# Weight-rounding steps moved from ScalarE to VectorE, and the first-pass score matmuls gated tile by tile

A Trainium2 kernel in raw Bass, reviewed for correctness before it was run.

## The reference

~~~python
import numpy as np
import jax
import jax.numpy as jnp
def _softmax(x, axis=-1):
    return jax.nn.softmax(x, axis=axis)
def _gelu(x):
    return jax.nn.gelu(x, approximate=True)
def _silu(x):
    return jax.nn.silu(x)
def _sigmoid(x):
    return jax.nn.sigmoid(x)
def _layernorm(x, axis=-1, eps=1e-05):
    m = jnp.mean(x, axis=axis, keepdims=True)
    v = jnp.var(x, axis=axis, keepdims=True)
    return (x - m) / jnp.sqrt(v + eps)
def _scatter_add(tgt, idx, src, axis=0):
    return tgt.at[idx].add(src)
def _segment_sum(src, seg, n):
    return jax.ops.segment_sum(src, seg, n)
kernel_name = 'mk_seq_preln_d1_jaxref_r8_70b0e6'
def setup_inputs(seed: int=0):
    np.random.seed(seed)
    _w = jnp.asarray
    def _L0_attn_setup():
        import jax, jax.numpy as jnp
        import numpy as np
        B, S, E = (2, 256, 256)
        H = 16
        D = E // H
        def _rope(x):
            s, d = (x.shape[1], x.shape[3])
            pos = jnp.arange(s, dtype=jnp.float32)[:, None]
            theta = jnp.repeat(-jnp.arange(0, d, 2, dtype=jnp.float32) / d, 2)
            theta = jnp.power(10000.0, theta)
            angles = pos * theta[None, :]
            cos = jnp.cos(angles)[None, :, None, :]
            sin = jnp.sin(angles)[None, :, None, :]
            x_shift = jnp.stack((-x[..., 1::2], x[..., ::2]), axis=-1).reshape(x.shape)
            return x * cos + x_shift * sin
        key = jax.random.key(seed)
        ks = jax.random.split(key, 9)
        sc = 1.0 / np.sqrt(E)
        return {'x': jax.random.normal(ks[0], (B, S, E), jnp.float32), 'Wq': jax.random.normal(ks[1], (E, E), jnp.float32) * sc, 'bq': jax.random.normal(ks[2], (E,), jnp.float32) * 0.01, 'Wk': jax.random.normal(ks[3], (E, E), jnp.float32) * sc, 'bk': jax.random.normal(ks[4], (E,), jnp.float32) * 0.01, 'Wv': jax.random.normal(ks[5], (E, E), jnp.float32) * sc, 'bv': jax.random.normal(ks[6], (E,), jnp.float32) * 0.01, 'Wo': jax.random.normal(ks[7], (E, E), jnp.float32) * sc, 'bo': jax.random.normal(ks[8], (E,), jnp.float32) * 0.01}
    _L0_attn_in = _L0_attn_setup()
    def _L0_ffn_setup():
        import jax, jax.numpy as jnp
        import numpy as np
        B, S, H, I = (1, 64, 256, 768)
        def _quantized_matmul(x, w, scale):
            wq = w.astype(jnp.float8_e4m3fn).astype(x.dtype)
            y = jnp.einsum('bsi,io->bso', x, wq)
            return y * scale
        key = jax.random.key(seed)
        ks = jax.random.split(key, 7)
        return {'x': jax.random.normal(ks[0], (B, S, H), dtype=jnp.float32), 'gate_w': jax.random.normal(ks[1], (H, I), dtype=jnp.float32) * 0.02, 'up_w': jax.random.normal(ks[2], (H, I), dtype=jnp.float32) * 0.02, 'down_w': jax.random.normal(ks[3], (I, H), dtype=jnp.float32) * 0.02, 'gate_scale': jax.random.uniform(ks[4], (I,), dtype=jnp.float32, minval=0.5, maxval=1.5), 'up_scale': jax.random.uniform(ks[5], (I,), dtype=jnp.float32, minval=0.5, maxval=1.5), 'down_scale': jax.random.uniform(ks[6], (H,), dtype=jnp.float32, minval=0.5, maxval=1.5)}
    _L0_ffn_in = _L0_ffn_setup()
    _d = {'L0_attn_x': _L0_attn_in['x'], 'L0_attn_Wq': _L0_attn_in['Wq'], 'L0_attn_bq': _L0_attn_in['bq'], 'L0_attn_Wk': _L0_attn_in['Wk'], 'L0_attn_bk': _L0_attn_in['bk'], 'L0_attn_Wv': _L0_attn_in['Wv'], 'L0_attn_bv': _L0_attn_in['bv'], 'L0_attn_Wo': _L0_attn_in['Wo'], 'L0_attn_bo': _L0_attn_in['bo'], 'L0_ffn_gate_w': _L0_ffn_in['gate_w'], 'L0_ffn_up_w': _L0_ffn_in['up_w'], 'L0_ffn_down_w': _L0_ffn_in['down_w'], 'L0_ffn_gate_scale': _L0_ffn_in['gate_scale'], 'L0_ffn_up_scale': _L0_ffn_in['up_scale'], 'L0_ffn_down_scale': _L0_ffn_in['down_scale']}
    _x0 = _d['L0_attn_x']
    _d['L0_attn_x'] = jax.random.normal(jax.random.fold_in(jax.random.key(seed), 1), (1, 1024, 256), dtype=_x0.dtype)
    del _x0
    return _d
def reference(L0_attn_x, L0_attn_Wq, L0_attn_bq, L0_attn_Wk, L0_attn_bk, L0_attn_Wv, L0_attn_bv, L0_attn_Wo, L0_attn_bo, L0_ffn_gate_w, L0_ffn_up_w, L0_ffn_down_w, L0_ffn_gate_scale, L0_ffn_up_scale, L0_ffn_down_scale):
    def _L0_attn_ref(x, Wq, bq, Wk, bk, Wv, bv, Wo, bo):
        import jax, jax.numpy as jnp
        import numpy as np
        B, S, E = (2, 256, 256)
        H = 16
        D = E // H
        def _rope(x):
            s, d = (x.shape[1], x.shape[3])
            pos = jnp.arange(s, dtype=jnp.float32)[:, None]
            theta = jnp.repeat(-jnp.arange(0, d, 2, dtype=jnp.float32) / d, 2)
            theta = jnp.power(10000.0, theta)
            angles = pos * theta[None, :]
            cos = jnp.cos(angles)[None, :, None, :]
            sin = jnp.sin(angles)[None, :, None, :]
            x_shift = jnp.stack((-x[..., 1::2], x[..., ::2]), axis=-1).reshape(x.shape)
            return x * cos + x_shift * sin
        b, s, e = x.shape
        xq = (jnp.einsum('bse,fe->bsf', x, Wq) + bq).reshape(b, s, H, D)
        xk = (jnp.einsum('bse,fe->bsf', x, Wk) + bk).reshape(b, s, H, D)
        xv = (jnp.einsum('bse,fe->bsf', x, Wv) + bv).reshape(b, s, H, D)
        xq = _rope(xq)
        xk = _rope(xk)
        scores = jnp.einsum('bqhd,bkhd->bhqk', xq, xk) / jnp.sqrt(jnp.float32(D))
        causal = jnp.triu(jnp.ones((s, s), bool), k=1)
        scores = jnp.where(causal[None, None], -jnp.inf, scores)
        attn = jax.nn.softmax(scores, axis=-1)
        out = jnp.einsum('bhqk,bkhd->bqhd', attn, xv).reshape(b, s, e)
        return jnp.einsum('bse,fe->bsf', out, Wo) + bo
    def _L0_ffn_ref(x, gate_w, up_w, down_w, gate_scale, up_scale, down_scale):
        import jax, jax.numpy as jnp
        import numpy as np
        B, S, H, I = (1, 64, 256, 768)
        def _quantized_matmul(x, w, scale):
            wq = w.astype(jnp.float8_e4m3fn).astype(x.dtype)
            y = jnp.einsum('bsi,io->bso', x, wq)
            return y * scale
        gate = jax.nn.silu(_quantized_matmul(x, gate_w, gate_scale))
        up = _quantized_matmul(x, up_w, up_scale)
        fuse = gate * up
        return _quantized_matmul(fuse, down_w, down_scale)
    x = L0_attn_x
    x = x + _L0_attn_ref(_layernorm(x, axis=-1), L0_attn_Wq, L0_attn_bq, L0_attn_Wk, L0_attn_bk, L0_attn_Wv, L0_attn_bv, L0_attn_Wo, L0_attn_bo)
    x = x + _L0_ffn_ref(_layernorm(x, axis=-1), L0_ffn_gate_w, L0_ffn_up_w, L0_ffn_down_w, L0_ffn_gate_scale, L0_ffn_up_scale, L0_ffn_down_scale)
    return x
_drawn_inputs = setup_inputs
def setup_inputs(seed=0):
    import zlib
    import numpy as np
    out = dict(_drawn_inputs(seed))
    spreads = {}
    factors = {'L0_attn_bq': 33.177,
     'L0_attn_bk': 31.291,
     'L0_attn_bv': 5.721,
     'L0_attn_bo': 5.959,
     'L0_ffn_gate_scale': 5.342,
     'L0_ffn_up_scale': 6.194,
     'L0_ffn_down_scale': 6.024}
    for name, (base, spread) in spreads.items():
        noise = np.random.default_rng([zlib.crc32(name.encode()), seed]).standard_normal(out[name].shape)
        drawn = base * np.exp(spread * noise) if base else spread * noise
        out[name] = jnp.asarray(drawn.astype(out[name].dtype))
    for name, factor in factors.items():
        out[name] = (out[name] * factor).astype(out[name].dtype)
    return out
~~~

## The kernel before

This version passed the check below.

Parts that the change does not touch are left out, as marked.

~~~python
import numpy as np
import concourse.bass as bass
from concourse import mybir
from concourse.alu_op_type import AluOpType as ALU
from contextlib import ExitStack
P = 128
PATIENCE = {}
FAVOUR = {
}
STACKS_BY_DVE = [4 * t for t in range(8)]
COS_BY_DVE = []
SPREAD_BY_DVE = []
WARM_UP = {("turn_w", 0): 8, ("turn_xn", 1): 3, ("qk", 0): 2}
FAR = []
MAX_AHEAD = 3
ROUND_AT = 60000.0
SECOND_PASS = list(range(8))
class Plan:
    HOP, HOP_TO_PE = 200.0, 290.0
    HOP_SAME = 80.0
    def __init__(self, patience, favour):
        self.steps, self.last = {}, {}
# ... lines 23 to 138 left out
def plan_steps(T, TC, NG, FK, C, work, weight_pieces):
# ... lines 140 to 142 left out
    NC = T // TC
# ... lines 144 to 158 left out
    for t in range(T):
        p.add(("stats", t), "vector", 335.0, [("x_in", t), at("mean", t - 2)])
        p.add(("mean", t), "vector", 80.0, [("stats", t), at("xn", t - 2)])
        p.add(("eps", t), "vector", 65.0, [("mean", t)])
        p.add(("power", t), "gpsimd", 464.0, [("eps", t)])
        p.add(("xn", t), "vector", 323.0, [("power", t), at("turn_xn", t - 2)])
        p.add(("bo", t), "gpsimd", 687.0, [("xn", t), ("bo_in", 0)])
        p.add(("turn_xn", t), "tensor", 220.0, [("xn", t)], banks=1)
        p.add(("xn_copy", t), "scalar", 264.0, [("turn_xn", t), at("v", t - 4)], frees=("turn_xn", t))
        p.add(("qk", t), "tensor", 1710.0, [("xn_copy", t), ("w_copy", 1)], banks=1)
        p.add(("bias", t), "vector", 600.0, [("qk", t), at("rope", t - 2), ("bias_in", 0)], frees=("qk", t))
        p.add(("v", t), "tensor", 860.0, [("qk", t), ("w_copy", 2)], banks=1)
        p.add(("bias_v", t), "vector", 335.0, [("v", t), ("bias_in", 1)], frees=("v", t))
        cos_dve = t in COS_BY_DVE
        if cos_dve:
            p.add(("rope_cos", t), "vector", 600.0, [("bias", t), ("rope_in", 0), at("rope_sum", t - 2)])
        p.add(("rope", t), "gpsimd", 1700.0 if cos_dve else 2830.0, [("bias", t), ("rope_in", 0), at("rope_sum", t - 2)])
        p.add(("rope_sum", t), "vector", 600.0, [("rope", t), ("rope_cos", t) if cos_dve else None, at("rest", t - 2)])
        spread = t in SPREAD_BY_DVE
# ... lines 178 to 180 left out
            p.add(("spread", t), "vector", 400.0, [("p1", t)])
        p.add(("p2", t), "scalar", 960.0, [("rest", t)])
        p.add(("p3", t), "gpsimd", 1200.0, [("p2", t)])
        for b in range(4):
            n = 4 * t + b
            p.add(("turn_stack", n), "tensor", 450.0, [("p3", t), ("spread", t) if spread else None, at("turn_stack", n - 1)], banks=1)
            if n in STACKS_BY_DVE:
                p.add(("stack_dve", n), "vector", 600.0, [("turn_stack", n)], frees=("turn_stack", n))
            else:
                p.add(("stack_act", n), "scalar", 904.0, [("turn_stack", n)], frees=("turn_stack", n))
    N = len(weight_pieces)
    p.add(("rounding_begins", 0), "clock", ROUND_AT)
    for n in range(N):
        p.add(("raw", n), "sync", 100.0, [at("rounded", n - 2), ("rounding_begins", 0)], late=2500.0)
        p.add(("exponent", n), "vector", 240.0, [("raw", n), at("round", n - 2)])
        p.add(("magic", n), "scalar", 900.0, [("exponent", n)])
        p.add(("round", n), "gpsimd", 1780.0, [("magic", n)])
        p.add(("check", n), "scalar", 900.0, [("round", n), at("rounded", n - 1)])
        p.add(("rounded", n), "gpsimd", 841.0, [("check", n)])
    for u, (c, g) in enumerate(units):
        stacks = [by_stack(n) for n in range(4 * TC * (c + 1))]
        for m, (_, _, _, w, _) in enumerate(pieces[u]):
            n = first_piece[u] + m
            p.add(("max", u, m), "tensor", w / 2.4 + 3.0,
                  [*stacks, flat(pieces, first_piece, n - 1, "max"),
                   flat(pieces, first_piece, n - MAX_AHEAD, "taken")], banks=1)
            p.add(("taken", u, m), "vector", w / 0.96 + 70.0, [("max", u, m), at("neg", u - 2)], frees=("max", u, m))
        for n in range(first_far[u], first_far[u + 1]):
            p.add(("far", n), "tensor", 430.0, stacks, banks=2)
            p.add(("far_taken", n), "vector", 1132.0, [("far", n), at("neg", u - 2)], frees=("far", n))
        p.add(("neg", u), "vector", 520.0, [("taken", u, len(pieces[u]) - 1), at("far_taken", first_far[u + 1] - 1),
                                            at("shift", u - 2)])
        p.add(("shift", u), "tensor", 150.0, [("neg", u)], banks=1)
        p.add(("shift_copy", u), "scalar", 478.0, [("shift", u), at("shift_in", u - 2)], frees=("shift", u))
        p.add(("shift_in", u), "sync", 200.0, [("shift_copy", u)], late=2300.0)
    for v, u in enumerate(SECOND_PASS):
        c, g = units[u]
        for m, (j, pair, q0) in enumerate(exps[v]):
            e, n = first_exp[v] + m, first_pv[v] + j
            p.add(("score", v, m), "tensor", 2 * (C - q0) / 2.4 + 6.0,
                  [("shift_in", u), flat(exps, first_exp, e - 1, "score"),
                   flat(exps, first_exp, e - 2, "exp")], banks=2)
            p.add(("exp", v, m), "scalar", 2 * (C - q0) / 1.2 + 51.0,
                  [("score", v, m), flat([e[::2] for e in exps], first_pv, n - 2, "pv")], frees=("score", v, m))
            if pair == 1:
                if j >= TC * c:
                    p.add(("mask", v, j), "gpsimd", 600.0, [("exp", v, m)])
                p.add(("pv", v, j), "tensor", 940.0 * (C - q0) / C,
                      [("exp", v, m), ("mask", v, j) if j >= TC * c else None,
                       ("bias_v", TC * (c + 1) - 1), ("o_copy", v - 1) if v and j == 0 else None],
                      banks=1 if j == 0 else 0)
        p.add(("o_copy", v), "scalar", 478.0, [("pv", v, exps[v][-1][0]), at("turn_o", v - 2)], frees=("pv", v, 0))
# ... lines 233 to 249 left out
    for n in range(FK * NC):
# ... lines 251 to 256 left out
        p.add(("fh", n), "scalar", 520.0, [("fuse", n), at("down", n - 2)])
        p.add(("fl", n), "gpsimd", 1225.0, [("fh", n)])
        p.add(("down", n), "tensor", 900.0, [("fl", n), at("scaled", 2 * c - 1) if it == 0 else None],
              banks=2 if it == 0 else 0)
    for c in range(NC):
        for b in range(2):
            k = 2 * c + b
            p.add(("scaled", k), "vector", 600.0, [("down", FK * (c + 1) - 1), at("out", k - 2)],
                  frees=("down", FK * c) if b else None)
            p.add(("out", k), "gpsimd", 1225.0, [("scaled", k), at("store", k - 2)])
            p.add(("store", k), "sync", 100.0, [("out", k)], late=2300.0)
    return p.solve()
def chunk_done(units, c):
    return max(v for v, u in enumerate(SECOND_PASS) if units[u][0] == c) + 1
def flat(lists, first, n, kind):
    if n < 0:
        return None
    u = max(i for i in range(len(lists)) if first[i] <= n)
    if kind == "pv":
        return (kind, u, n - first[u])
    return (kind, u, n - first[u])
def build(nc, x, Wq, bq, Wk, bk, Wv, bv, Wo, bo, gate_w, up_w, down_w, gate_scale, up_scale,
          down_scale, cos_t, sin_t, causal, ident, out):
    fp32, bf16, fp32r, i32 = mybir.dt.float32, mybir.dt.bfloat16, mybir.dt.float32r, mybir.dt.int32
    ACT = mybir.ActivationFunctionType
    AX = mybir.AxisListType
    S, E = x.shape[1], x.shape[2]
    H, D = 16, 16
    F = gate_w.shape[1]
    T = S // P
    EK = E // P
    FK = F // P
    C = 512
    NC = S // C
    TC = C // P
    G = 4
    NG = H // G
    LEAST = 2.0 ** -6
    MAGIC = 1.5 * 2.0 ** 20
    SCALE = 1.0 / float(np.sqrt(D))
    STACK = 6 * D
    ROWS = STACK + 2
    X_LOADS = [(0, 1), (1, 2), (2, 4), (4, T)]
    P1_BLOCKS = (slice(0, 3), slice(1, 6, 2))
    P2_BLOCKS = (slice(3, 5), slice(0, 5, 4))
    P3_BLOCKS = (slice(5, 6), slice(2, 3))
    P1_FIRST, P1_OTHERS = (slice(0, 1), slice(1, 2)), (slice(1, 3), slice(3, 6, 2))
    P2_FIRST = (slice(3, 4), slice(0, 1))
    work = Work(T, TC, NG, G, C)
    units, second, pieces, far, exps = work.units, work.second, work.pieces, work.far, work.exps
    first_piece, first_far, first_exp, first_pv = work.first_piece, work.first_far, work.first_exp, work.first_pv
    WP = 384
    weight_pieces = []
    for m in range(2):
# ... lines 311 to 314 left out
    with ctx:
        def sb(name, shape, dt=fp32, scope=ctx):
            return scope.enter_context(nc.sbuf_tensor(name, shape, dt))
        def sem(name):
            return ctx.enter_context(nc.semaphore(name))
# ... lines 320 to 339 left out
        half_gu = sb("half_gu", [P, FK])
        w_raw = sb("w_raw", [P, 2, WP])
        w_exp = sb("w_exp", [P, 2, WP])
        w_chk = sb("w_chk", [P, WP])
        maxes = sb("maxes", [P, 2, 2, G * TC])
        max_all = sb("max_all", [P, 2, G * TC])
        neg_max = sb("neg_max", [P, 2, TC, 2, G], bf16)
        max_rows = sb("max_rows", [2 * G, 2, C], bf16)
        max_junk = sb("max_junk", [P, 4, C], bf16)
        stats = sb("stats", [P, 2, 6])
        mean_var = sb("mean_var", [P, 2, 2])
        var_eps = sb("var_eps", [P, 2, 1])
        rstd = sb("rstd", [P, 2, 1])
        stats2 = sb("stats2", [P, 2, 6])
        mean_var2 = sb("mean_var2", [P, 2, 2])
        var_eps2 = sb("var_eps2", [P, 2, 1])
        rstd2 = sb("rstd2", [P, 2, 1])
        minus_least = sb("minus_least", [P, 1])
        minus_half = sb("minus_half", [P, 1])
        inv_sum = sb("inv_sum", [P, 2, TC, G])
        loaded = ExitStack()
        w_in = sb("w_in", [P, 4, EK, E], scope=loaded)
        loaded.close()
        attn_s = sb("attn_s", [P, T, E])
        o_sb = sb("o_sb", [P, 2, C])
        early = ExitStack()
        def sa(name, shape, dt=fp32):
            return sb(name, shape, dt, early)
        w_t = sa("w_t", [P, EK, 3 * E])
        bias_bc = sa("bias_bc", [P, 3 * E])
        cos_sb = sa("cos_sb", [P, T, D])
        sin_sb = sa("sin_sb", [P, T, D])
        xn = sa("xn", [P, 2, E])
# ... lines 373 to 391 left out
        ps = ctx.enter_context(nc.psum_tensor("ps", [P, 8, C], fp32))
# ... lines 393 to 400 left out
        warm_set = sem("warm_set")
        half_set, ones_set, v_pads_set, ident_ready = (sem("half_set"), sem("ones_set"), sem("v_pads_set"),
                                                       sem("ident_ready"))
        w_turned, w_copied = sem("w_turned"), sem("w_copied")
        stats_ready, mean_ready, stats2_ready, mean2_ready = (sem("stats_ready"), sem("mean_ready"),
                                                              sem("stats2_ready"), sem("mean2_ready"))
        var_ready, rstd_ready, xn_ready, bo_added = sem("var_ready"), sem("rstd_ready"), sem("xn_ready"), sem("bo_added")
        xn_turned, xn_copied, qk_done, v_done = sem("xn_turned"), sem("xn_copied"), sem("qk_done"), sem("v_done")
        qk_biased, v_biased = sem("qk_biased"), sem("v_biased")
        rope_mul, rope_done = sem("rope_mul"), sem("rope_done")
        p1_ready, rest_ready, p2_ready, p3_ready = (sem("p1_ready"), sem("rest_ready"),
                                                    sem("p2_ready"), sem("p3_ready"))
        p1_spread, rope_cos_done, stack_turned = sem("p1_spread"), sem("rope_cos_done"), sem("stack_turned")
        stack_dve, stack_act = sem("stack_dve"), sem("stack_act")
        exponent_ready, magic_ready, piece_cut = sem("exponent_ready"), sem("magic_ready"), sem("piece_cut")
        least_set, above_least, piece_blown_up = sem("least_set"), sem("above_least"), sem("piece_blown_up")
        piece_checked, piece_rounded = sem("piece_checked"), sem("piece_rounded")
        max_scored, max_taken = sem("max_scored"), sem("max_taken")
        far_scored, far_taken = sem("far_scored"), sem("far_taken")
        neg_ready, shift_turned, shift_copied = sem("neg_ready"), sem("shift_turned"), sem("shift_copied")
        scored, exp_done, masked = sem("scored"), sem("exp_done"), sem("masked")
        pv_done, o_copied, o_turned, normed = sem("pv_done"), sem("o_copied"), sem("o_turned"), sem("normed")
        attn_turned, attn_copied = sem("attn_turned"), sem("attn_copied")
        projected, resid_done = sem("projected"), sem("resid_done")
        var2_ready, rstd2_ready, xn2_ready = sem("var2_ready"), sem("rstd2_ready"), sem("xn2_ready")
        xn2_turned, xh_ready, xl_ready = sem("xn2_turned"), sem("xh_ready"), sem("xl_ready")
        gate_done, tanh_done, gated_done = sem("gate_done"), sem("tanh_done"), sem("gated_done")
        up_done, fuse_done = sem("up_done"), sem("fuse_done")
        fh_ready, fl_ready, down_done = sem("fh_ready"), sem("fl_ready"), sem("down_done")
        scaled_done, out_ready = sem("scaled_done"), sem("out_ready")
        dve_step = sem("dve_step")
        block = ctx.enter_context(nc.Block())
        w_dst = [w_gate, w_up, w_down]
        piece_width = [min(WP, w_dst[m].shape[2] - c0) for m, _, c0 in weight_pieces]
        def heads(buf, n, side):
            return buf[:, n % 2, side * E:(side + 1) * E].rearrange("p (h d) -> p h d", d=D)
# ... lines 437 to 442 left out
        def stack_copy(n):
            t, b = divmod(n, 4)
            return ((q_stack, k_stack)[b // 2][0:STACK, 8 * (b % 2):8 * (b % 2) + 8, t * P:(t + 1) * P],
                    ps[0:STACK, banks_of["turn_stack", n][0], :].bitcast(bf16).rearrange("p (h s) -> p h s", h=8))
        def dve_stacks(tiles):
            return len([n for n in STACKS_BY_DVE if n < 4 * tiles])
        def unit_of_far(n):
            return max(u for u in range(len(units)) if first_far[u] <= n)
        @block.sync
        def _(sp):
# ... lines 453 to 484 left out
            for step in order["sync"]:
                kind, n = step
                if kind == "raw":
                    m, kt, c0 = weight_pieces[n]
                    if n >= 2:
                        sp.wait_ge(piece_rounded, n - 1)
                    sp.dma_start(w_raw[:, n % 2, 0:piece_width[n]],
                                 (gate_w, up_w, down_w)[m][kt * P:(kt + 1) * P, c0:c0 + piece_width[n]]
                                 ).then_inc(raw_in[n % 2], 16)
                elif kind == "shift_in":
                    c, g = units[n]
                    sp.wait_ge(shift_copied, n + 1)
                    for p in range(2):
                        sp.dma_start(q_stack[STACK + p:STACK + p + 1, g * G:(g + 1) * G, c * C:(c + 1) * C],
                                     max_rows[p * G:(p + 1) * G, n % 2, :]).then_inc(shift_in[n], 16)
                elif kind == "store":
                    t = 2 * n
                    sp.wait_ge(out_ready, n + 1)
                    sp.dma_start(out[0, t * P:(t + 2) * P, :].rearrange("(t p) e -> p t e", p=P),
                                 out_sb[:, n % 2, :, :]).then_inc(stored[n], 16)
            for s in stored:
                sp.wait_ge(s, 16)
        @block.gpsimd
        def _(pool):
            nc.gpsimd.memset(warm[:, :], 0.0).then_inc(warm_set, 1)
            nc.gpsimd.memset(minus_half[:, :], -0.5).then_inc(half_set, 1)
            nc.gpsimd.memset(minus_least[:, :], -LEAST).then_inc(least_set, 1)
            pool.wait_ge(half_set, 1)
            nc.gpsimd.memset(ones_row[:, :], 1.0).then_inc(ones_set, 1)
            pool.wait_ge(ones_set, 1)
            for step in order["gpsimd"]:
                kind, n = step[:2]
                if kind == "power":
                    pool.wait_ge(var_ready, n + 1)
                    nc.gpsimd.tensor_tensor(rstd[:, n % 2, :], var_eps[:, n % 2, :], minus_half[:, :],
                                            ALU.pow).then_inc(rstd_ready, 1)
                elif kind == "bo":
                    if n == 0:
                        pool.wait_ge(bo_in, 16)
                    pool.wait_ge(xn_ready, n + 1)
                    nc.gpsimd.tensor_tensor(x_sb[:, n, :], x_sb[:, n, :], bo_bc[:, :], ALU.add).then_inc(bo_added, 1)
                elif kind == "rope":
                    if n == 0:
# ... lines 528 to 534 left out
                    if n not in COS_BY_DVE:
                        nc.gpsimd.tensor_tensor(qk_cos[:, n % 2, :].rearrange("p (h d) -> p h d", d=D),
                                                qk[:, n % 2, :].rearrange("p (h d) -> p h d", d=D),
                                                cos_sb[:, n, :].unsqueeze(1).to_broadcast([P, 2 * H, D]), ALU.mult)
                    for a in range(2):
                        last = nc.gpsimd.tensor_tensor(o[:, :, :, a], v[:, :, :, 1 - a],
                                                       s[:, :, a].unsqueeze(1).to_broadcast([P, 2 * H, D // 2]), ALU.mult)
                    last.then_inc(rope_mul, 1)
                elif kind == "p3":
                    pool.wait_ge(p2_ready, n + 1)
                    for side in range(2):
                        last = nc.gpsimd.tensor_tensor(blocks(n, side, P3_BLOCKS), one(rest, n, side),
                                                       blocks(n, side, P2_FIRST), ALU.subtract)
                    last.then_inc(p3_ready, 1)
                elif kind == "round":
                    raw, e = w_raw[:, n % 2, 0:piece_width[n]], w_exp[:, n % 2, 0:piece_width[n]]
                    pool.wait_ge(magic_ready, n + 1)
                    nc.gpsimd.tensor_tensor(raw, raw, e, ALU.add).then_inc(piece_cut, 1)
                    pool.wait_ge(piece_cut, 2 * n + 1)
                    nc.gpsimd.tensor_tensor(raw, raw, e, ALU.subtract).then_inc(piece_cut, 1)
                elif kind == "rounded":
                    m, kt, c0 = weight_pieces[n]
                    w = piece_width[n]
                    pool.wait_ge(piece_checked, n + 1)
                    nc.gpsimd.tensor_tensor(w_dst[m][:, kt, c0:c0 + w], w_raw[:, n % 2, 0:w], w_chk[:, 0:w],
                                            ALU.add).then_inc(piece_rounded, 1)
                elif kind == "mask":
                    v, j = step[1:]
# ... lines 563 to 584 left out
        def _(act):
# ... lines 586 to 591 left out
            for step in order["scalar"]:
# ... lines 593 to 607 left out
                    if n >= 2:
                        act.wait_ge(stack_turned, 4 * (n - 1))
                    for side in range(2):
                        dst = blocks(n, side, P1_FIRST if n in SPREAD_BY_DVE else P1_BLOCKS)
                        last = nc.scalar.copy(dst, spread(one(qk_rot, n, side), dst))
                    last.then_inc(p1_ready, 1)
                elif kind == "p2":
                    act.wait_ge(rest_ready, n + 1)
                    for side in range(2):
                        dst = blocks(n, side, P2_BLOCKS)
                        last = nc.scalar.copy(dst, spread(one(rest, n, side), dst))
                    last.then_inc(p2_ready, 1)
                elif kind == "stack_act":
                    act.wait_ge(stack_turned, n + 1)
                    nc.scalar.copy(*stack_copy(n)).then_inc(stack_act, 1)
                elif kind == "magic":
                    w = piece_width[n]
                    e = w_exp[:, n % 2, 0:w]
                    if n == 0:
                        act.wait_ge(least_set, 1)
                    act.wait_ge(exponent_ready, n + 1)
                    nc.scalar.activation(e, e, ACT.Relu, bias=minus_least[:, :]).then_inc(above_least, 1)
                    act.wait_ge(above_least, n + 1)
                    nc.scalar.activation(e, e, ACT.Copy, bias=MAGIC * LEAST, scale=MAGIC).then_inc(magic_ready, 1)
                elif kind == "check":
                    w = piece_width[n]
                    act.wait_ge(piece_cut, 2 * (n + 1))
                    if n >= 1:
                        act.wait_ge(piece_rounded, n)
                    nc.scalar.activation(w_chk[:, 0:w], w_raw[:, n % 2, 0:w], ACT.Copy,
                                         scale=float(np.finfo(np.float32).max) / 464.0).then_inc(piece_blown_up, 1)
                    act.wait_ge(piece_blown_up, n + 1)
                    nc.scalar.activation(w_chk[:, 0:w], w_chk[:, 0:w], ACT.Copy, scale=0.0).then_inc(piece_checked, 1)
                elif kind == "exp":
                    v, m = step[1:]
                    j, pair, q0 = exps[v][m]
                    k = first_pv[v] + j
                    b0, b1 = banks_of["score", v, m]
                    act.wait_ge(scored, first_exp[v] + m + 1)
                    if k >= 2:
                        act.wait_ge(pv_done, k - 1)
                    nc.scalar.activation(probs[:, k % 2, 2 * pair:2 * pair + 2, q0:C],
                                         ps[:, b0:b1 + 1:b1 - b0, q0:C], ACT.Exp, scale=SCALE).then_inc(exp_done, 1)
                elif kind == "shift_copy":
                    act.wait_ge(shift_turned, n + 1)
                    if n >= 2:
                        act.wait_ge(shift_in[n - 2], 32)
                    nc.scalar.copy(max_rows[:, n % 2, :],
# ... lines 656 to 668 left out
                elif kind == "xh":
                    c, i = divmod(n, TC)
                    act.wait_ge(xn2_turned, n + 1)
                    if c >= 1 and i == 0:
                        act.wait_ge(up_done, FK * c)
                    nc.scalar.copy(xh[:, :, i * P:(i + 1) * P],
                                   ps[:, banks_of["turn_xn2", n][0], 0:EK * P].rearrange("p (k s) -> p k s", k=EK)
                                   ).then_inc(xh_ready, 1)
                elif kind == "tanh":
# ... lines 678 to 681 left out
                    nc.scalar.activation(tanh_sb[:, n % 2, :], ps[:, banks_of["gate", n][0], :], ACT.Tanh,
                                         scale=half_gate[:, it:it + 1]).then_inc(tanh_done, 1)
                elif kind == "fh":
                    act.wait_ge(fuse_done, n + 1)
# ... lines 686 to 689 left out
        def _(dve):
# ... lines 691 to 697 left out
            for step in order["vector"]:
# ... lines 699 to 712 left out
                elif kind == "xn":
# ... lines 714 to 716 left out
                    nc.vector.tensor_scalar(xn[:, n % 2, :], x_sb[:, n, :], mean_var[:, n % 2, 0:1], rstd[:, n % 2, :],
                                            ALU.subtract, ALU.mult).then_inc(xn_ready, 1)
                elif kind == "bias":
                    if n == 0:
# ... lines 721 to 731 left out
                elif kind == "rope_cos":
# ... lines 733 to 737 left out
                    nc.vector.tensor_tensor(qk_cos[:, n % 2, :].rearrange("p (h d) -> p h d", d=D),
                                            qk[:, n % 2, :].rearrange("p (h d) -> p h d", d=D),
                                            cos_sb[:, n, :].unsqueeze(1).to_broadcast([P, 2 * H, D]),
                                            ALU.mult).then_inc(rope_cos_done, 1)
                elif kind == "rope_sum":
                    dve.wait_ge(rope_mul, n + 1)
# ... lines 744 to 757 left out
                elif kind == "spread":
                    dve.wait_ge(p1_ready, n + 1)
                    for side in range(2):
                        dst = blocks(n, side, P1_OTHERS)
                        last = nc.vector.tensor_copy(dst, spread(blocks(n, side, P1_FIRST), dst))
                    last.then_inc(p1_spread, 1)
                elif kind == "stack_dve":
                    dve.wait_ge(stack_turned, n + 1)
                    nc.vector.tensor_copy(*stack_copy(n)).then_inc(stack_dve, 1)
                elif kind == "exponent":
                    w = piece_width[n]
                    dve.wait_ge(raw_in[n % 2], 16 * (n // 2 + 1))
                    if n >= 2:
                        dve.wait_ge(piece_cut, 2 * (n - 1))
                    nc.vector.tensor_scalar(w_exp[:, n % 2, 0:w].bitcast(i32), w_raw[:, n % 2, 0:w].bitcast(i32),
                                            0x7F800000, None, ALU.bitwise_and).then_inc(exponent_ready, 1)
                elif kind == "taken":
                    u, m = step[1:]
                    h, t, k0, w, diagonal = pieces[u][m]
                    k = first_piece[u] + m
                    col = (t % TC) * G + h
                    bank = banks_of["max", u, m][0]
                    if k == 0:
                        dve.wait_ge(mask_in, 16)
                    if m == 0 and u >= 2:
                        dve.wait_ge(neg_ready, u - 1)
                    if k >= 4 and k % 2 == 0:
                        dve.wait_ge(max_taken, k - 2)
                    dve.wait_ge(max_scored, k + 1)
                    if diagonal:
                        nc.vector.tensor_tensor_reduce(
                            out=max_junk[:, k % 4, 0:w], in0=ps[:, bank, 0:w], in1=causal_sb[:, C - w:C],
                            scale=1.0, scalar=-3.0e38, op0=ALU.add, op1=ALU.max,
                            accum_out=maxes[:, u % 2, k0 // C, col:col + 1]).then_inc(max_taken, 1)
                    else:
# ... lines 793 to 803 left out
                elif kind == "neg":
                    c, i = units[n][0], n % 2
                    if first_far[n + 1]:
                        dve.wait_ge(far_taken, first_far[n + 1])
                    dve.wait_ge(max_taken, first_piece[n + 1])
                    top = maxes[:, i, 0, :]
                    if c >= 1:
                        then_wait(nc.vector.tensor_tensor(max_all[:, i, :], maxes[:, i, 0, :], maxes[:, i, 1, :], ALU.max))
                        top = max_all[:, i, :]
                    if n >= 2:
                        dve.wait_ge(shift_turned, n - 1)
                    top = top.rearrange("p (t h) -> p t h", h=G)
                    then_wait(nc.vector.tensor_scalar(neg_max[:, i, :, 0, :], top, -1.0, None, ALU.mult))
                    nc.vector.scalar_tensor_tensor(neg_max[:, i, :, 1, :], top, -1.0, neg_max[:, i, :, 0, :],
                                                   ALU.mult, ALU.subtract).then_inc(neg_ready, 1)
                elif kind == "norm":
                    c, g = second[n]
# ... lines 821 to 823 left out
                    nc.vector.tensor_tensor(attn_s[:, TC * c:TC * (c + 1), g * G * D:(g + 1) * G * D]
                                            .rearrange("p t (h d) -> p t h d", d=D), o[:, :, :, 0:D],
                                            inv_sum[:, n % 2, :, :].unsqueeze(3).to_broadcast([P, TC, G, D]),
                                            ALU.mult).then_inc(normed, 1)
                elif kind == "resid":
                    dve.wait_ge(projected, n + 1)
# ... lines 830 to 845 left out
                elif kind == "xn2":
# ... lines 847 to 849 left out
                    nc.vector.tensor_scalar(xn2[:, n % 2, :], x_sb[:, n, :], mean_var2[:, n % 2, 0:1], rstd2[:, n % 2, :],
                                            ALU.subtract, ALU.mult).then_inc(xn2_ready, 1)
                elif kind == "xl":
                    c, i = divmod(n, TC)
# ... lines 854 to 857 left out
                elif kind == "gated":
# ... lines 859 to 861 left out
                    nc.vector.scalar_tensor_tensor(gated[:, n % 2, :], tanh_sb[:, n % 2, :], 1.0,
                                                   ps[:, banks_of["gate", n][0], :], ALU.add, ALU.mult).then_inc(gated_done, 1)
                elif kind == "fuse":
                    it = n % FK
                    if n == 0:
                        then_wait(nc.vector.tensor_tensor(half_gu[:, :], half_gate[:, :], up_col[:, :], ALU.mult))
                    dve.wait_ge(up_done, n + 1)
                    dve.wait_ge(gated_done, n + 1)
                    if n >= 2:
                        dve.wait_ge(fl_ready, n - 1)
                    nc.vector.scalar_tensor_tensor(fuse[:, n % 2, :], gated[:, n % 2, :], half_gu[:, it:it + 1],
                                                   ps[:, banks_of["up", n][0], :], ALU.mult, ALU.mult).then_inc(fuse_done, 1)
                elif kind == "scaled":
                    c, b = divmod(n, 2)
# ... lines 876 to 878 left out
                    nc.vector.tensor_tensor(scaled[:, b, :, :],
                                            ps[:, banks_of["down", FK * c][b], :].rearrange("p (t e) -> p t e", t=2),
                                            down_bc[:, :].unsqueeze(1).to_broadcast([P, 2, E]), ALU.mult).then_inc(scaled_done, 1)
                if step == ("bias", T - 1):
                    dve.wait_ge(scale_in, 48)
                    then_wait(nc.vector.tensor_scalar(half_gate[:, :], gate_col[:, :], 0.5, None, ALU.mult))
        @block.tensor
        def _(pe):
# ... lines 887 to 902 left out
            for step in order["tensor"]:
# ... lines 904 to 943 left out
                    if n == 0:
                        pe.wait_ge(ident_ready, 1)
                    pe.wait_ge(p3_ready, t + 1)
                    if t in SPREAD_BY_DVE:
                        pe.wait_ge(p1_spread, SPREAD_BY_DVE.index(t) + 1)
                    o = ps[0:STACK, bank[0], :].bitcast(bf16)
                    for h in range(8):
                        last = nc.tensor.transpose(o[:, h * P:(h + 1) * P],
                                                   parts[:, t % 2, 8 * b + h, :, :].rearrange("p b d -> p (b d)"),
                                                   ident_bf[:, :])
                    last.then_inc(stack_turned, 1)
                elif kind == "max":
                    u, m = step[1:]
                    c, g = units[u]
                    h, t, k0, w, _ = pieces[u][m]
                    if m == 0:
                        tiles = TC * (c + 1)
                        if dve_stacks(tiles):
                            pe.wait_ge(stack_dve, dve_stacks(tiles))
                        pe.wait_ge(stack_act, 4 * tiles - dve_stacks(tiles))
                    nc.tensor.matmul(ps[:, bank[0], 0:w], q_stack[0:STACK, g * G + h, t * P:(t + 1) * P],
                                     k_stack[0:STACK, g * G + h, k0:k0 + w], start=True, stop=True).then_inc(max_scored, 1)
                elif kind == "far":
                    u = unit_of_far(n)
                    g = units[u][1]
                    t, pair = far[u][n - first_far[u]]
                    if n == 0:
                        if dve_stacks(T):
                            pe.wait_ge(stack_dve, dve_stacks(T))
                        pe.wait_ge(stack_act, 4 * T - dve_stacks(T))
                    for i in range(2):
                        h = g * G + 2 * pair + i
                        last = nc.tensor.matmul(ps[:, bank[i], :], q_stack[0:STACK, h, t * P:(t + 1) * P],
                                                k_stack[0:STACK, h, 0:C], start=True, stop=True)
                    last.then_inc(far_scored, 1)
# ... lines 979 to 1019 left out
                elif kind == "turn_attn":
                    if n == 0:
                        if dve_stacks(T):
                            pe.wait_ge(stack_dve, dve_stacks(T))
                        pe.wait_ge(stack_act, 4 * T - dve_stacks(T))
                    pe.wait_ge(normed, chunk_done(units, n // TC))
                    for k in range(EK):
# ... lines 1027 to 1041 left out
                elif kind in ("gate", "up"):
# ... lines 1043 to 1046 left out
                    if kind == "gate" and n == 0:
                        pe.wait_ge(piece_rounded, len(weight_pieces))
                    w, done = (w_gate, gate_done) if kind == "gate" else (w_up, up_done)
                    for k in range(EK):
# ... lines 1051 to 1066 left out
_INS = ['L0_attn_x', 'L0_attn_Wq', 'L0_attn_bq', 'L0_attn_Wk', 'L0_attn_bk', 'L0_attn_Wv', 'L0_attn_bv',
        'L0_attn_Wo', 'L0_attn_bo', 'L0_ffn_gate_w', 'L0_ffn_up_w', 'L0_ffn_down_w', 'L0_ffn_gate_scale',
        'L0_ffn_up_scale', 'L0_ffn_down_scale']
def _constants():
    S, D, C = 1024, 16, 512
# ... lines 1072 to 1079 left out
def kernel(**inputs):
# ... lines 1081 to 1084 left out
    for name, a in [(n, inputs[n]) for n in _INS] + list(_constants().items()):
        a = np.ascontiguousarray(a)
        arrays[f"in_{name}_dram"] = a
        args.append(nc.dram_tensor(f"in_{name}_dram", a.shape, mybir.dt.from_np(a.dtype), kind="ExternalInput").ap())
    out = nc.dram_tensor("out_0_dram", (1, 1024, 256), mybir.dt.float32, kind="ExternalOutput").ap()
# ... lines 1090 to 1093 left out
~~~

## The change

The change takes load off ScalarE by computing the rounding constant and the overflow check of the fp8 weight rounding on VectorE, each as one two-operation `tensor_scalar` in place of two activations. It also lets the first-pass maximum matmuls of a query tile start once that tile's q and k stacks and all earlier ones are copied, where they used to wait for the whole 512-row chunk. The planner gets the new engines, costs and dependencies, and the constants and semaphores that only the old activations used are removed.

~~~diff
--- before.py
+++ after.py
@@ -192,18 +192,18 @@
     p.add(("rounding_begins", 0), "clock", ROUND_AT)
     for n in range(N):
         p.add(("raw", n), "sync", 100.0, [at("rounded", n - 2), ("rounding_begins", 0)], late=2500.0)
         p.add(("exponent", n), "vector", 240.0, [("raw", n), at("round", n - 2)])
-        p.add(("magic", n), "scalar", 900.0, [("exponent", n)])
+        p.add(("magic", n), "vector", 240.0, [("exponent", n)])
         p.add(("round", n), "gpsimd", 1780.0, [("magic", n)])
-        p.add(("check", n), "scalar", 900.0, [("round", n), at("rounded", n - 1)])
+        p.add(("check", n), "vector", 240.0, [("round", n), at("rounded", n - 1)])
         p.add(("rounded", n), "gpsimd", 841.0, [("check", n)])
     for u, (c, g) in enumerate(units):
         stacks = [by_stack(n) for n in range(4 * TC * (c + 1))]
-        for m, (_, _, _, w, _) in enumerate(pieces[u]):
+        for m, (_, t, _, w, _) in enumerate(pieces[u]):
             n = first_piece[u] + m
             p.add(("max", u, m), "tensor", w / 2.4 + 3.0,
-                  [*stacks, flat(pieces, first_piece, n - 1, "max"),
+                  [*stacks[:4 * (t + 1)], flat(pieces, first_piece, n - 1, "max"),
                    flat(pieces, first_piece, n - MAX_AHEAD, "taken")], banks=1)
             p.add(("taken", u, m), "vector", w / 0.96 + 70.0, [("max", u, m), at("neg", u - 2)], frees=("max", u, m))
         for n in range(first_far[u], first_far[u + 1]):
             p.add(("far", n), "tensor", 430.0, stacks, banks=2)
@@ -290,10 +290,8 @@
     NC = S // C
     TC = C // P
     G = 4
     NG = H // G
-    LEAST = 2.0 ** -6
-    MAGIC = 1.5 * 2.0 ** 20
     SCALE = 1.0 / float(np.sqrt(D))
     STACK = 6 * D
     ROWS = STACK + 2
     X_LOADS = [(0, 1), (1, 2), (2, 4), (4, T)]
@@ -353,9 +351,8 @@
         stats2 = sb("stats2", [P, 2, 6])
         mean_var2 = sb("mean_var2", [P, 2, 2])
         var_eps2 = sb("var_eps2", [P, 2, 1])
         rstd2 = sb("rstd2", [P, 2, 1])
-        minus_least = sb("minus_least", [P, 1])
         minus_half = sb("minus_half", [P, 1])
         inv_sum = sb("inv_sum", [P, 2, TC, G])
         loaded = ExitStack()
         w_in = sb("w_in", [P, 4, EK, E], scope=loaded)
@@ -412,9 +409,8 @@
                                                     sem("p2_ready"), sem("p3_ready"))
         p1_spread, rope_cos_done, stack_turned = sem("p1_spread"), sem("rope_cos_done"), sem("stack_turned")
         stack_dve, stack_act = sem("stack_dve"), sem("stack_act")
         exponent_ready, magic_ready, piece_cut = sem("exponent_ready"), sem("magic_ready"), sem("piece_cut")
-        least_set, above_least, piece_blown_up = sem("least_set"), sem("above_least"), sem("piece_blown_up")
         piece_checked, piece_rounded = sem("piece_checked"), sem("piece_rounded")
         max_scored, max_taken = sem("max_scored"), sem("max_taken")
         far_scored, far_taken = sem("far_scored"), sem("far_taken")
         neg_ready, shift_turned, shift_copied = sem("neg_ready"), sem("shift_turned"), sem("shift_copied")
@@ -507,9 +503,8 @@
         @block.gpsimd
         def _(pool):
             nc.gpsimd.memset(warm[:, :], 0.0).then_inc(warm_set, 1)
             nc.gpsimd.memset(minus_half[:, :], -0.5).then_inc(half_set, 1)
-            nc.gpsimd.memset(minus_least[:, :], -LEAST).then_inc(least_set, 1)
             pool.wait_ge(half_set, 1)
             nc.gpsimd.memset(ones_row[:, :], 1.0).then_inc(ones_set, 1)
             pool.wait_ge(ones_set, 1)
             for step in order["gpsimd"]:
@@ -619,26 +614,8 @@
                     last.then_inc(p2_ready, 1)
                 elif kind == "stack_act":
                     act.wait_ge(stack_turned, n + 1)
                     nc.scalar.copy(*stack_copy(n)).then_inc(stack_act, 1)
-                elif kind == "magic":
-                    w = piece_width[n]
-                    e = w_exp[:, n % 2, 0:w]
-                    if n == 0:
-                        act.wait_ge(least_set, 1)
-                    act.wait_ge(exponent_ready, n + 1)
-                    nc.scalar.activation(e, e, ACT.Relu, bias=minus_least[:, :]).then_inc(above_least, 1)
-                    act.wait_ge(above_least, n + 1)
-                    nc.scalar.activation(e, e, ACT.Copy, bias=MAGIC * LEAST, scale=MAGIC).then_inc(magic_ready, 1)
-                elif kind == "check":
-                    w = piece_width[n]
-                    act.wait_ge(piece_cut, 2 * (n + 1))
-                    if n >= 1:
-                        act.wait_ge(piece_rounded, n)
-                    nc.scalar.activation(w_chk[:, 0:w], w_raw[:, n % 2, 0:w], ACT.Copy,
-                                         scale=float(np.finfo(np.float32).max) / 464.0).then_inc(piece_blown_up, 1)
-                    act.wait_ge(piece_blown_up, n + 1)
-                    nc.scalar.activation(w_chk[:, 0:w], w_chk[:, 0:w], ACT.Copy, scale=0.0).then_inc(piece_checked, 1)
                 elif kind == "exp":
                     v, m = step[1:]
                     j, pair, q0 = exps[v][m]
                     k = first_pv[v] + j
@@ -770,8 +747,20 @@
                     if n >= 2:
                         dve.wait_ge(piece_cut, 2 * (n - 1))
                     nc.vector.tensor_scalar(w_exp[:, n % 2, 0:w].bitcast(i32), w_raw[:, n % 2, 0:w].bitcast(i32),
                                             0x7F800000, None, ALU.bitwise_and).then_inc(exponent_ready, 1)
+                elif kind == "magic":
+                    w = piece_width[n]
+                    dve.wait_ge(exponent_ready, n + 1)
+                    nc.vector.tensor_scalar(w_exp[:, n % 2, 0:w], w_exp[:, n % 2, 0:w], 2.0 ** -6, 1.5 * 2.0 ** 20,
+                                            ALU.max, ALU.mult).then_inc(magic_ready, 1)
+                elif kind == "check":
+                    w = piece_width[n]
+                    dve.wait_ge(piece_cut, 2 * (n + 1))
+                    if n >= 1:
+                        dve.wait_ge(piece_rounded, n)
+                    nc.vector.tensor_scalar(w_chk[:, 0:w], w_raw[:, n % 2, 0:w], float(np.finfo(np.float32).max) / 464.0,
+                                            0.0, ALU.mult, ALU.mult).then_inc(piece_checked, 1)
                 elif kind == "taken":
                     u, m = step[1:]
                     h, t, k0, w, diagonal = pieces[u][m]
                     k = first_piece[u] + m
@@ -955,13 +944,13 @@
                 elif kind == "max":
                     u, m = step[1:]
                     c, g = units[u]
                     h, t, k0, w, _ = pieces[u][m]
-                    if m == 0:
-                        tiles = TC * (c + 1)
-                        if dve_stacks(tiles):
-                            pe.wait_ge(stack_dve, dve_stacks(tiles))
-                        pe.wait_ge(stack_act, 4 * tiles - dve_stacks(tiles))
+                    if g == 0 and (m == 0 or pieces[u][m - 1][1] != t):
+                        if dve_stacks(t + 1):
+                            pe.wait_ge(stack_dve, dve_stacks(t + 1))
+                        if 4 * (t + 1) > dve_stacks(t + 1):
+                            pe.wait_ge(stack_act, 4 * (t + 1) - dve_stacks(t + 1))
                     nc.tensor.matmul(ps[:, bank[0], 0:w], q_stack[0:STACK, g * G + h, t * P:(t + 1) * P],
                                      k_stack[0:STACK, g * G + h, k0:k0 + w], start=True, stop=True).then_inc(max_scored, 1)
                 elif kind == "far":
                     u = unit_of_far(n)
~~~

## The check

The check is the build for the chip, then a run in the instruction-level simulator with its race detector on. The run must end, and the outputs must be finite and agree with the reference within bounds. The ways it can end:

A. it passes
B. a data race: two accesses to the same memory (SBUF, PSUM or DRAM) that nothing orders, a PSUM bank conflict among them
C. a semaphore race: a wait that different increments can meet, or an increment or clear that is not ordered with a wait and can change what the wait sees
D. deadlock or hang: instructions wait on each other for ever, whether the build finds the cycle, the simulator stops, or the run times out
E. NaN or inf turns up in an output or on the way
F. wrong values: finite, but they differ from the reference by more than the check allows
G. a read of memory that was never written or still holds another tile's data, or an access out of bounds
H. the build refuses the kernel: no space, an operand or instruction that the hardware rules do not allow, or a check of the builder such as low-precision accumulation
I. the chip stops the program with an error

## The review, before the run

**Numerics of `magic`.** The old pair gave `MAGIC*relu(e-LEAST) + MAGIC*LEAST`, which equals `MAGIC*max(e, LEAST)`. The new instruction computes `max(e, 2^-6) * 1.5*2^20`. For an exponent value 2^k the constant's ulp is 2^(k+20-23) = 2^(k-3), the e4m3 step. A zero weight gives e = 0 and the 2^-6 floor. The result is unchanged.

**Numerics of `check`.** `raw * (FLT_MAX/464) * 0` is zero for finite products. With weights near 0.1 the product is about 7e34, so no inf times zero arises.

**`w_exp`.** DVE `exponent` n writes it, and DVE `magic` n rewrites it in place after `dve.wait_ge(exponent_ready, n + 1)`. The same-engine read after write is therefore held by a semaphore. Pool `round` n reads it after `magic_ready >= n+1`. `exponent` n+2 reuses the slot after `piece_cut >= 2*(n+1)`, which comes after both Pool reads of piece n.

**`w_chk` (single buffer).** `check` n waits `piece_rounded >= n`, so `rounded` n-1 has read the buffer. Pool waits `piece_checked >= n+1` before reading the new contents.

**`w_raw`.** `check` n waits `piece_cut >= 2*(n+1)`, and both Pool passes increment once each. The reload of piece n+2 waits `piece_rounded >= n+1`. The chain exponent, magic, round, check, rounded covers every earlier reader.

**Semaphores.** `exponent_ready`, `magic_ready` and `piece_checked` now each have DVE as their only incrementer, one per piece. `least_set`, `above_least` and `piece_blown_up` lose every increment and wait shown.

**Deadlock in the rounding loop.** DVE and Pool now alternate. The plan carries each wait: magic on exponent, round on magic, check on round and `rounded` n-1, rounded on check. Engine orders taken from the solved plan therefore satisfy them.

**Stack gating.** Tile t has stacks 4t to 4t+3, one by DVE and three by ACT. The new waits are `stack_dve >= t+1` and `stack_act >= 3(t+1)`: 1 and 3 for t=0, 4 and 12 for t=3, 8 and 24 for t=7. The final counts equal the old whole-chunk counts. They identify tiles only if copies of each kind run in index order, which the old 16-stack gate already needed.

**Operand reach.** A diagonal piece uses `causal_sb[:, C-w:C]`, so its keys end at (t+1)*128. A non-diagonal piece lies in an earlier chunk, because `maxes` is indexed by `k0 // C`. Nothing beyond tile t is read. Later copies write other columns of `q_stack` and `k_stack`.

**Units with g > 0.** They carry no wait and rely on PE program order. The plan chains each `max` on the previous one, and the g = 0 unit covers every tile of its chunk. This needs g = 0 first within a chunk; `Work` is hidden, but chunk-by-group order is the natural reading. Whenever t changes the wait is re-emitted, so a head-major piece order is also safe.

**Early `taken`.** It may now interleave with the projection phase. `max_junk` has four slots guarded by `max_taken >= k-2` on even k, so k-4 is done for either parity. `maxes` waits for `neg_ready`. The mask wait at k = 0 remains.

**PSUM.** Each `max` has a planned bank, is freed by `taken`, and uses `start=True, stop=True`. The bank-reuse waits are in hidden code and must follow the plan, since the shown `max` code contains none.

**Overlaid SBUF.** The `early` buffers are presumably reused later. `turn_attn` n=0 still waits for all 32 stacks, so that path does not depend on the removed chunk gate. Rounding scratch and the maximum buffers are allocated outside `early`.

**Build.** The `tensor_scalar` forms are plain fp32. Dropping a `[P, 1]` fp32 tensor keeps 4-byte alignment.

The least trusted place is the re-solved schedule: hidden code could rely on an order that the earlier maxima now disturb, either in overlaid buffers or in the all-stacks wait of `turn_attn`. That wait already existed, and the second pass of four units comes well after the last stack by the planned costs.

Chances: A 86%, B 5%, C 1%, D 3%, E 1%, F 1%, G 1%, H 2%, I 0%.

Forecast: A

## The result

The version passed the check.

## Which parts matter

Each of these was run through the same check:

- the change without its part at lines 774 to 963 (from `elif kind == "taken":`) of the kernel before: deadlocked ("DeadlockException: Deadlock detected! / simulate(): machine quiescent with 23 timeline(s) still parked — deadlock: /   core 0 I-1105: parked on SemWait { wait: SyncWait { sync_type: semaphore, id: 166, ant_name: Some("max_scored"), wait_mode: sem_ge_imm, wait_value: Some(1), wait_reg: None }, receive_overhead_ns: 7 }")

## Why

**Stack gate, against a race.** `STACKS_BY_DVE = [4 * t for t in range(8)]` gives each tile one stack copied by DVE and three by ACT. For tile t the new waits come to `stack_dve >= t + 1` and `stack_act >= 3(t + 1)`. That is 1 and 3 at t = 0, 4 and 12 at t = 3, and 8 and 24 at t = 7. The wait is issued when `g == 0 and (m == 0 or pieces[u][m - 1][1] != t)`, so each change of tile meets it again. The matmul reads the q columns of tile t. A diagonal piece ends its keys with tile t, because its mask is `causal_sb[:, C - w:C]`. A wait on t in place of t + 1 would have let it read columns still being copied.

**Stack gate, against a deadlock.** The engine orders come from the plan, so the plan must name at least the stacks that the emitted waits ask for. The plan uses `*stacks[:4 * (t + 1)]` and the waits sum to 4(t + 1). If the plan asked for fewer stacks than the PE waits for, a `max` could be placed ahead of work that it then waits on.

**The run with a part left out.** That part covers lines 774 to 963: both the new DVE handlers for `magic` and `check`, inserted before `taken`, and the new PE gate. Without it the run deadlocks, with an instruction parked on `max_scored` at value 1. In the code shown, that is `dve.wait_ge(max_scored, k + 1)` at k = 0, and the increment comes from the first `max` matmul on PE. Two routes could lead there:

- The old gate stands before that matmul and asks for all four tiles of the chunk, 4 DVE and 12 ACT copies. The plan now lets the `max` come after fewer. If the PE order puts a later tile's `turn_stack` behind the `max`, PE waits on itself. If the DVE order puts a later `stack_dve` behind the first `taken`, DVE waits for PE and PE for DVE.
- With no `magic` handler on either engine, nothing increments `magic_ready`, so Pool stops at `pool.wait_ge(magic_ready, n + 1)` for n = 0. Any `p3` that Pool holds after that never runs, and its stacks never come. To block the first `max` it would have to be a `p3` of tiles 0 to 3. The plan holds `raw` back until `ROUND_AT = 60000.0`, while the printed Pool costs of four tiles (`power`, `bo`, `rope`, `p3`) sum to about 21000.

The first route is the likelier by those planned times. The message names one of 23 parked timelines, and the solved order is not printed, so it does not prove which. Dropping the gate alone, or the handlers alone, was not run. The run does show that the rest of the change, the plan edits included, cannot stand without these code edits.

**Rounding chain.** `exponent` and `magic` now both write `w_exp` on DVE; `dve.wait_ge(exponent_ready, n + 1)` orders them. Pool reads after `magic_ready`. `w_chk` is single: `dve.wait_ge(piece_rounded, n)` keeps `check` n behind the Pool add of piece n-1. The plan has the same edges, such as `[("round", n), at("rounded", n - 1)]`. Without the wait on `exponent_ready`, the in-place `magic` would have nothing but issue order behind it.

**Numbers.** The old constant, `MAGIC * relu(e - LEAST) + MAGIC * LEAST`, equals `max(e, 2^-6) * 1.5 * 2^20`. The check multiplies by FLT_MAX/464, about 7.3e35, so a weight near 0.1 gives about 7e34 and then zero. A weight whose product overflows would give NaN; no run shown exercises that.

**Not settled.** Units with g > 0 carry no stack wait and rely on a g = 0 unit earlier in PE order; `Work` is left out. The counts also rely on each engine copying the stacks of earlier tiles first. The pass supports both for this schedule.

## On a chip

The pass leaves timing open: by the Trainium skill's "SBUF — State Buffer", a `tensor_scalar` in a 2-port mode locks the port pair shared with GpSimd for its whole length, so the new DVE steps may delay Pool. An overflowing product in `check` is also untried. No chip run is shown.

## The review in hindsight

The forecast was right. What decided it was the count in "Stack gating": 1 and 3 at t = 0, up to 8 and 24 at t = 7, with the old gate's totals at t = 3 and t = 7, together with the buffer waits for `w_exp`, `w_chk` and `w_raw`.

There is one real gap. "Deadlock in the rounding loop" compares plan edges with emitted waits for the rounding steps only. The gate was examined for early reads and counts, yet the plan's `*stacks[:4 * (t + 1)]` was never set beside the 4(t + 1) of the PE waits. By that match the gate waits for nothing that the plan does not put before the `max`, and both lines are in the diff. The run with a part left out ended in a deadlock, and the old gate under the new plan is its likelier route, so this was the comparison to write down. The review did name the re-solved schedule as the least trusted place, but its examples, overlaid buffers and the `turn_attn` wait, were not this gate.

## What to carry to other kernels

Where a planner decides engine order and separate code emits the waits, compare the two edge by edge after every change: each wait on a planned step must be covered by a planned dependency. When a step moves to another engine, check that its handler, its plan entry and its semaphore increments moved together; the run with the handlers and the gate left out deadlocked. When a gate is narrowed, work out its counts for the first and last tile and check the operand reach against them.
